# A change to a kernel

A Trainium2 kernel in raw Bass. Each change is traced through the code before it is run; then its result is given, and at the end why.

## The inputs

From the reference program:

~~~python
kernel_name = 'mk_adaln_d1_jaxref_r8_66064e'
_drawn_inputs = setup_inputs
def setup_inputs(seed: int=0):
    np.random.seed(seed)
    _w = jnp.asarray
    def _L0_attn_setup():
        import jax, jax.numpy as jnp
        import numpy as np
        H = 16
        def _split_heads(t):
            B, N, D = t.shape
            return t.reshape(B, N, H, D // H).transpose(0, 2, 1, 3)
        key = jax.random.key(seed)
        ks = jax.random.split(key, 9)
        B, N, D = (4, 512, 128)
        mk = lambda k, shape: jax.random.normal(k, shape, dtype=jnp.float32) * 0.02
        return {'x': jax.random.normal(ks[0], (B, N, D), dtype=jnp.float32), 'Wq': mk(ks[1], (D, D)), 'bq': mk(ks[2], (D,)), 'Wk': mk(ks[3], (D, D)), 'bk': mk(ks[4], (D,)), 'Wv': mk(ks[5], (D, D)), 'bv': mk(ks[6], (D,)), 'Wo': mk(ks[7], (D, D)), 'bo': mk(ks[8], (D,))}
    _L0_attn_in = _L0_attn_setup()
    def _L0_ffn_setup():
        import jax, jax.numpy as jnp
        import numpy as np
        D = 128
        E = 8
        K = 2
        DF = 512
        B, S = (2, 256)
        EPS_LN = 1e-05
        EPS_TOPK = 1e-08
        def _xavier(key, shape, fan_in, fan_out, dtype=jnp.float32):
            bound = float(np.sqrt(6.0 / (fan_in + fan_out)))
            return jax.random.uniform(key, shape, dtype, -bound, bound)
        key = jax.random.key(seed)
        kx, kg, k1, k2 = jax.random.split(key, 4)
        return {'x': jax.random.normal(kx, (B, S, D), jnp.float32), 'gamma': jnp.ones((D,), jnp.float32), 'beta': jnp.zeros((D,), jnp.float32), 'Wg': _xavier(kg, (E, D), D, E), 'bg': jnp.zeros((E,), jnp.float32), 'W1': _xavier(k1, (E, DF, D), D, DF), 'b1': jnp.zeros((E, DF), jnp.float32), 'W2': _xavier(k2, (E, D, DF), DF, D), 'b2': jnp.zeros((E, D), jnp.float32)}
    _L0_ffn_in = _L0_ffn_setup()
    _L0_c = _w((lambda *s: np.random.randn(*s).astype(np.float32) * 0.05)(8, 128))
    _L0_wmod = _w((lambda *s: np.random.randn(*s).astype(np.float32) * 0.05)(128, 6 * 128) * 128 ** (-0.5))
    _d = {'L0_attn_x': _L0_attn_in['x'], 'L0_attn_Wq': _L0_attn_in['Wq'], 'L0_attn_bq': _L0_attn_in['bq'], 'L0_attn_Wk': _L0_attn_in['Wk'], 'L0_attn_bk': _L0_attn_in['bk'], 'L0_attn_Wv': _L0_attn_in['Wv'], 'L0_attn_bv': _L0_attn_in['bv'], 'L0_attn_Wo': _L0_attn_in['Wo'], 'L0_attn_bo': _L0_attn_in['bo'], 'L0_ffn_gamma': _L0_ffn_in['gamma'], 'L0_ffn_beta': _L0_ffn_in['beta'], 'L0_ffn_Wg': _L0_ffn_in['Wg'], 'L0_ffn_bg': _L0_ffn_in['bg'], 'L0_ffn_W1': _L0_ffn_in['W1'], 'L0_ffn_b1': _L0_ffn_in['b1'], 'L0_ffn_W2': _L0_ffn_in['W2'], 'L0_ffn_b2': _L0_ffn_in['b2'], 'L0_c': _L0_c, 'L0_wmod': _L0_wmod}
    _x0 = _d['L0_attn_x']
    _d['L0_attn_x'] = jax.random.normal(jax.random.fold_in(jax.random.key(seed), 1), (8, 512, 128), dtype=_x0.dtype)
    del _x0
    return _d
def setup_inputs(seed=0):
    import zlib
    import numpy as np
    out = dict(_drawn_inputs(seed))
    spreads = {'L0_ffn_gamma': (1.0, 0.2),
     'L0_ffn_beta': (0.0, 0.307),
     'L0_ffn_bg': (0.0, 0.529),
     'L0_ffn_b1': (0.0, 0.526),
     'L0_ffn_b2': (0.0, 0.432)}
    factors = {'L0_attn_Wq': 8.0,
     'L0_attn_bq': 8.0,
     'L0_attn_Wv': 8.0,
     'L0_attn_bv': 8.0,
     'L0_attn_Wo': 8.0,
     'L0_attn_bo': 8.0}
    for name, (base, spread) in spreads.items():
        noise = np.random.default_rng([zlib.crc32(name.encode()), seed]).standard_normal(out[name].shape)
        drawn = base * np.exp(spread * noise) if base else spread * noise
        out[name] = jnp.asarray(drawn.astype(out[name].dtype))
    for name, factor in factors.items():
        out[name] = (out[name] * factor).astype(out[name].dtype)
    return out
~~~

## The kernel

This version passes the check below.

~~~python
from contextlib import ExitStack
import concourse.bass as bass
from concourse import mybir
F32 = mybir.dt.float32
F32R = mybir.dt.float32r
ACT = mybir.ActivationFunctionType
ALU = mybir.AluOpType
AX = mybir.AxisListType
P = 128
NB = 8
NJ = 4
TOK = P * NJ
G = 4
NG = NB // G
HEADS, DH = 16, 8
E = 8
CH = 4
NCH = E * CH
LAG = 3
RING = 4
LEAD = 6
STAGES = 30
STEPS = (NB - 1) * LEAD + STAGES
B_STEP = (NB - 1) * LEAD + 16
EARLY = 1
GATES_STEP = (G - 1) * LEAD + STAGES - 1
EPS_LN = 1e-5
EPS_TOPK = 1e-8
S_QK = (DH ** 0.5) ** (-0.25)
ds = bass.ds
def adaln_block(nc, x, wqv, wo, bqv, bo, gb, wg, bg, w12, b1, b2, c_t, wmod, mod_dram, w_dram, out):
    with ExitStack() as ctx:
        def sb(name, shape, dt=F32):
            return ctx.enter_context(nc.sbuf_tensor(name, shape, dt))
        names = {}
        def sem(name):
            names[name] = ctx.enter_context(nc.semaphore(name))
            return names[name]
        X = sb("X", [P, NB * TOK])
        WH = sb("WH", [P, 2 * E * 512], F32R)
        WL = sb("WL", [P, 2 * E * 512], F32R)
        XH = sb("XH", [P, NB * TOK], F32R)
        XL = sb("XL", [P, NB * TOK], F32R)
        ROWS = sb("ROWS", [P, NB, 5, P])
        HH = sb("HH", [P, RING, TOK], F32R)
        HL = sb("HL", [P, RING, TOK], F32R)
        STAGE = sb("STAGE", [P, 2, 512])
        WQV = sb("WQV", [P, 2, P])
        WO = sb("WO", [P, P])
        WG = sb("WG", [P, E])
        B1 = sb("B1", [P, NCH])
        B2 = sb("B2", [P, E])
        GB = sb("GB", [P, 2])
        BQV = sb("BQV", [64, 2, P], F32R)
        ONESR = sb("ONESR", [P, P], F32R)
        BG = sb("BG", [1, E])
        CT = sb("CT", [P, NB])
        SIL = sb("SIL", [P, 4, NB])
        MODT = sb("MODT", [P, 2, NB])
        IDENT = sb("IDENT", [P, P])
        HMASK = sb("HMASK", [P, HEADS, DH])
        NHALF = sb("NHALF", [P, NJ])
        RANK = sb("RANK", [P, E])
        ST = sb("ST", [P, 3, NB * NJ, 6])
        MV = sb("MV", [P, 3, NB * NJ, 2])
        VE = sb("VE", [P, 3, NB * NJ])
        RSTD = sb("RSTD", [P, 3, NB * NJ])
        NMR = sb("NMR", [P, 3, NB * NJ])
        SM = sb("SM", [P, 2, 3, HEADS * NJ])
        CTX = sb("CTX", [P, G, P])
        RDEN = sb("RDEN", [P, 2, G])
        MS = CTX
        GT = sb("GT", [P, 5, G * NJ, E])
        GS = sb("GS", [P, 8, G * NJ])
        WT = sb("WT", [P, P])
        ARENA = sb("ARENA", [P, 5 * G * TOK])
        def area(k):
            return ARENA[:, k * G * TOK:(k + 1) * G * TOK].rearrange("p (i n) -> p i n", i=G)
        XN, HT, V, EX, PR = (area(k) for k in range(5))
        WMOD = ARENA[:, 4 * G * TOK:4 * G * TOK + 6 * P]
        MOD8 = ARENA[0:NB, 4 * G * TOK + 6 * P:4 * G * TOK + 11 * P].rearrange("p (r n) -> p r n", r=5)
        MAG8 = ARENA[0:NB, 3 * G * TOK:3 * G * TOK + 6 * P].rearrange("p (k r n) -> p k r n", k=3, r=2)
        BRAW = ARENA[0:64, 3 * G * TOK + 6 * P:3 * G * TOK + 8 * P].rearrange("p (k n) -> p k n", k=2)
        BO = ARENA[0:NB, 3 * G * TOK + 8 * P:3 * G * TOK + 9 * P]
        ONES = ARENA[:, 3 * G * TOK + 9 * P:3 * G * TOK + 10 * P]
        HF = HT
        ACC, YW, YT, OT = (XN[:, k, :] for k in range(4))
        WB = ARENA[:, 3 * G * TOK:3 * G * TOK + E * TOK].rearrange("p (e n) -> p e n", e=E)
        bank = [ctx.enter_context(nc.psum_tensor(f"bank{k}", [P, 512], F32)) for k in range(8)]
        ld_x = [sem(f"ld_x{b}") for b in range(NB)]
        ld_mod, ld_qv, ld_small, ld_rows = sem("ld_mod"), sem("ld_qv"), sem("ld_small"), sem("ld_rows")
        ld_w = [sem("ld_w0"), sem("ld_w1")]
        s_const, s_pc, s_zero, s_es, s_sil, s_bqv, s_modp, s_modt, s_mod8p, s_mod8, s_dset, st_mod = (
            sem(n) for n in ("s_const", "s_pc", "s_zero", "s_es", "s_sil", "s_bqv", "s_modp", "s_modt", "s_mod8p",
                             "s_mod8", "s_dset", "st_mod"))
        (s_st, s_mv, s_ve, s_rstd) = ([sem(f"{n}{k}") for k in range(3)] for n in ("s_st", "s_mv", "s_ve", "s_rstd"))
        s_nmr = {k: sem(f"s_nmr{k}") for k in (0, 2)}
        (s_xn1, s_xg, s_xn1t, s_h1, s_q, s_v, s_mx, s_qs, s_vc, s_e, s_sm, s_rc, s_p, s_kx, s_pt, s_ptc, s_ctx, s_ct,
         s_m, s_ms, s_att, s_x1, s_xn2, s_t2, s_h2, s_xn3, s_xn3t, s_xf, s_xh, s_xl, s_lg, s_wt, s_wtc,
         s_r1, s_res) = (sem(n) for n in (
             "s_xn1", "s_xg", "s_xn1t", "s_h1", "s_q", "s_v", "s_mx", "s_qs", "s_vc", "s_e", "s_sm", "s_rc", "s_p",
             "s_kx", "s_pt", "s_ptc", "s_ctx", "s_ct", "s_m", "s_ms", "s_att", "s_x1", "s_xn2", "s_t2", "s_h2",
             "s_xn3", "s_xn3t", "s_xf", "s_xh", "s_xl", "s_lg", "s_wt", "s_wtc", "s_r1", "s_res"))
        s_qc, s_top, s_gz, s_gez, s_gate, s_w = sem("s_qc"), sem("s_top"), sem("s_gz"), sem("s_gez"), sem("s_gate"), sem("s_w")
        s_wh, s_wl = sem("s_wh"), sem("s_wl")
        st_w = [sem("st_w0"), sem("st_w1")]
        s_pre, s_gelu, s_hl, s_used, s_yread, s_acc, s_yt, s_ytt, s_o1, s_res2, st_out = (
            sem(n) for n in ("s_pre", "s_gelu", "s_hl", "s_used", "s_yread", "s_acc", "s_yt", "s_ytt", "s_o1",
                             "s_res2", "st_out"))
        ld_wb = [sem(f"ld_wb{e}") for e in range(E)]
        block = ctx.enter_context(nc.Block())
        x_p = x.rearrange("b (p j) d -> p b (j d)", j=NJ)
        out_p = out.rearrange("b (p j) d -> p b (j d)", j=NJ)
        heads = "p (m k) -> p m k"
        def tok(t, j):
            return t[:, j * P:(j + 1) * P]
        def per_token(t):
            return t.rearrange("p (j d) -> p j d", j=NJ)
        def at_step(t, engine_stages):
            for b in range(NB):
                stage = engine_stages.get(t - b * LEAD)
                if stage is not None:
                    stage(b)
        def first_statistics(t):
            return [t + 1] if t < NB - 1 else []
        def early_chunks(t):
            return range(EARLY * (t - B_STEP), EARLY * (t - B_STEP + 1)) if t >= B_STEP else range(0)
        LATE = EARLY * (STEPS - B_STEP)
        def weights_of_step(t):
            k = (t - 12) // 2
            return [k] if (t - 12) % 2 == 0 and 0 <= k < 2 * E else []
        def xs(b):
            return slice(b * TOK, (b + 1) * TOK)
        @block.sync
        def _(sp):
            sp.dma_start(CT[:], c_t).then_inc(ld_mod, 16)
            sp.dma_start(WMOD, wmod).then_inc(ld_mod, 16)
            for b in range(NB):
                sp.dma_start(X[:, b * TOK:(b + 1) * TOK], x_p[:, b, :]).then_inc(ld_x[b], 16)
            def weight_load(k):
                if k >= 2:
                    sp.wait_ge(s_wl, k - 1)
                sp.dma_start(STAGE[:, k % 2, :], w12[:, k * 512:(k + 1) * 512]).then_inc(ld_w[k % 2], 16)
            def gates_load(e):
                sp.dma_start(per_token(WB[:, e, :]), w_dram[0:1, :, e, :].to_broadcast([P, NJ, P])).then_inc(ld_wb[e], 16)
            weight_load(0)
            weight_load(1)
            sp.wait_ge(s_mod8, 1)
            sp.dma_start(mod_dram, MOD8[:]).then_inc(st_mod, 16)
            sp.wait_ge(st_mod, 16)
            sp.dma_start(ROWS[:], mod_dram.unsqueeze(0).to_broadcast([P, NB, 5, P])).then_inc(ld_rows, 16)
            for k in range(2, 2 * E):
                weight_load(k)
            sp.wait_ge(st_w[0], 16)
            sp.wait_ge(s_ct, NB)
            for e in range(E // 2):
                gates_load(e)
            sp.wait_ge(s_lg, NB)
            sp.wait_ge(s_xl, NB)
            for e in range(E // 2, E):
                gates_load(e)
            sp.wait_ge(st_w[1], 16)
            with sp.Fori(1, NB) as b:
                for e in range(E):
                    sp.wait_ge(s_yread, (b - 1) * E + e + 1)
                    sp.dma_start(per_token(WB[:, e, :]),
                                 w_dram[ds(b, 1), :, e, :].to_broadcast([P, NJ, P])).then_inc(ld_wb[e], 16)
                    if e == 3:
                        sp.wait_ge(s_res2, b)
                        sp.dma_start(out_p[:, ds(b - 1, 1), :], X[:, ds((b - 1) * TOK, TOK)]).then_inc(st_out, 16)
            sp.wait_ge(s_res2, NB)
            sp.dma_start(out_p[:, NB - 1, :], X[:, (NB - 1) * TOK:NB * TOK]).then_inc(st_out, 16)
            sp.wait_ge(st_out, 16 * NB)
        @block.gpsimd
        def _(pool):
            pl = nc.gpsimd
            pl.memset(IDENT[:], 0.0).then_inc(s_pc, 1)
            pl.memset(HMASK[:], S_QK * S_QK).then_inc(s_pc, 1)
            pl.memset(NHALF[:], -0.5).then_inc(s_pc, 1)
            pl.memset(ONES[:], 1.0).then_inc(s_const, 1)
            pool.wait_ge(s_pc, 3)
            pl.affine_select(out=IDENT[:], in_=IDENT[:], compare_op=ALU.not_equal, fill=1.0, base=0,
                             pattern=[[-1, P]], channel_multiplier=1).then_inc(s_const, 1)
            pl.affine_select(out=HMASK[:], in_=HMASK[:], compare_op=ALU.is_ge, fill=0.0, base=0,
                             pattern=[[-DH, HEADS], [0, DH]], channel_multiplier=1).then_inc(s_pc, 1)
            pool.wait_ge(s_pc, 4)
            pl.affine_select(out=HMASK[:], in_=HMASK[:], compare_op=ALU.is_ge, fill=0.0, base=DH - 1,
                             pattern=[[DH, HEADS], [0, DH]], channel_multiplier=-1).then_inc(s_const, 1)
            def rstd(k, b):
                at = slice(b * NJ, (b + 1) * NJ)
                pool.wait_ge(s_mv[k], b + 1)
                pl.tensor_scalar(VE[:, k, at], MV[:, k, at, 1], EPS_LN, None, ALU.add).then_inc(s_ve[k], 1)
                pool.wait_ge(s_ve[k], b + 1)
                pl.tensor_tensor(RSTD[:, k, at], VE[:, k, at], NHALF[:], ALU.pow).then_inc(s_rstd[k], 1)
            def weight_lo(k):
                pool.wait_ge(s_wh, k + 1)
                at = slice(k * 512, (k + 1) * 512)
                pl.tensor_tensor(WL[:, at], STAGE[:, k % 2, :], WH[:, at].bitcast(F32), ALU.subtract).then_inc(s_wl, 1)
            def first_norm(b):
                rstd(0, b)
            def add_bias(b):
                if b == 0:
                    pool.wait_ge(ld_rows, 16)
                xb = per_token(X[:, xs(b)])
                pool.wait_ge(s_xn1, b + 1)
                pl.tensor_tensor(xb, xb, ROWS[:, b:b + 1, 4, :].to_broadcast([P, NJ, P]), ALU.add).then_inc(s_xg, 1)
            def second_norm(b):
                rstd(1, b)
            def scale_norm(b):
                pool.wait_ge(s_xn2, b + 1)
                pl.tensor_tensor(per_token(V[:, b % G, :]), per_token(XN[:, b % G, :]),
                                 ROWS[:, b:b + 1, 2, :].to_broadcast([P, NJ, P]), ALU.mult).then_inc(s_t2, 1)
            def third_norm(b):
                rstd(2, b)
            def residual(b):
                h2 = per_token(V[:, b % G, :])
                pool.wait_ge(s_xn3, b + 1)
                pl.tensor_tensor(h2, h2, ROWS[:, b:b + 1, 3, :].to_broadcast([P, NJ, P]), ALU.mult).then_inc(s_r1, 1)
                pool.wait_ge(s_r1, b + 1)
                pl.tensor_tensor(X[:, xs(b)], X[:, xs(b)], V[:, b % G, :], ALU.add).then_inc(s_res, 1)
            stages = {10: add_bias, 17: second_norm, 19: scale_norm, 21: third_norm, 26: residual}
            first_norm(0)
            for t in range(STEPS):
                at_step(t, stages)
                for b in first_statistics(t):
                    first_norm(b)
                for k in weights_of_step(t):
                    weight_lo(k)
        @block.scalar
        def _(act):
            act.dma_start(WQV[:], wqv).then_inc(ld_qv, 16)
            act.wait_ge(s_zero, 1)
            for part in (0, 32):
                act.dma_start(BRAW[part:part + 1, :, :], bqv).then_inc(ld_qv, 16)
            act.wait_ge(ld_mod, 32)
            nc.scalar.activation(SIL[:, 0, :], CT[:], ACT.Exp, scale=-1.0).then_inc(s_es, 1)
            for dst, src in ((WO[:], wo), (WG[:], wg), (B1[:], b1), (B2[:], b2), (GB[:], gb),
                             (BO[:], bo.to_broadcast([NB, P])), (BG[:], bg)):
                act.dma_start(dst, src).then_inc(ld_small, 16)
            def norm(k, b, src, done):
                act.wait_ge(s_nmr[k], b + 1)
                for j in range(NJ):
                    a = b * NJ + j
                    last = nc.scalar.activation(tok(XN[:, b % G, :], j), tok(src, j), ACT.Identity,
                                                bias=NMR[:, k, a:a + 1], scale=RSTD[:, k, a:a + 1])
                last.then_inc(done, 1)
            def weight_hi(k):
                act.wait_ge(ld_w[k % 2], (k // 2 + 1) * 16)
                nc.scalar.activation(WH[:, k * 512:(k + 1) * 512], STAGE[:, k % 2, :], ACT.Copy).then_inc(s_wh, 1)
            def gates_store(g):
                act.wait_ge(s_wt, g + 1)
                if g > 0:
                    act.wait_ge(st_w[g - 1], 16)
                nc.scalar.activation(WT[:], bank[7][:, 0:P], ACT.Copy).then_inc(s_wtc, 1)
                act.wait_ge(s_wtc, g + 1)
                act.dma_start(w_dram[g * G:(g + 1) * G].rearrange("b j e p -> (b j e) p"), WT[:]).then_inc(st_w[g], 16)
            def first_norm(b):
                if b >= G:
                    act.wait_ge(s_xn3t, b - G + 1)
                norm(0, b, X[:, xs(b)], s_xn1)
            def modulate(b):
                if b == 0:
                    act.wait_ge(s_modt, 1)
                act.wait_ge(s_xn1t, b + 1)
                nc.scalar.activation(HT[:, b % G, :], bank[0][:], ACT.Identity, bias=MODT[:, 1, b:b + 1],
                                     scale=MODT[:, 0, b:b + 1]).then_inc(s_h1, 1)
            def exponentials(b):
                act.wait_ge(s_v, b + 1)
                if b >= G:
                    act.wait_ge(s_res, b - G + 1)
                nc.scalar.activation(V[:, b % G, :], bank[4][:], ACT.Copy).then_inc(s_vc, 1)
                act.wait_ge(s_qs, b + 1)
                nc.scalar.activation(EX[:, b % G, :], EX[:, b % G, :], ACT.Exp).then_inc(s_e, 1)
            def keys(b):
                act.wait_ge(s_p, b + 1)
                nc.scalar.activation(EX[:, b % G, :], PR[:, b % G, :], ACT.Exp, scale=S_QK).then_inc(s_kx, 1)
            def queries(b):
                act.wait_ge(s_pt, b + 1)
                nc.scalar.activation(HT[:, b % G, :], bank[3][:], ACT.Copy).then_inc(s_qc, 1)
                act.wait_ge(s_qc, b + 1)
                nc.scalar.activation(bank[3][:], bank[3][:], ACT.Exp, scale=S_QK,
                                     accum_out=RDEN[:, 0, b % G:b % G + 1]).then_inc(s_ptc, 1)
            def third_norm(b):
                norm(2, b, V[:, b % G, :], s_xn3)
            def experts_input(b):
                if b == 0:
                    act.wait_ge(ld_small, 112)
                act.wait_ge(s_xn3t, b + 1)
                nc.scalar.activation(PR[:, b % G, :], bank[7][:], ACT.Identity,
                                     bias=GB[:, 1:2], scale=GB[:, 0:1]).then_inc(s_xf, 1)
                act.wait_ge(s_xf, b + 1)
                nc.scalar.activation(XH[:, xs(b)], PR[:, b % G, :], ACT.Copy).then_inc(s_xh, 1)
            def gates_exp(g):
                act.wait_ge(s_gz, (g + 1) * G)
                nc.scalar.activation(GT[:, 1, :, :], GT[:, 0, :, :], ACT.Exp).then_inc(s_gez, 1)
            def gelus(b, chunks, first):
                for n in chunks:
                    slot = n % RING
                    done = b * NCH + n
                    act.wait_ge(s_pre, done + 1)
                    if not (first and n < RING):
                        act.wait_ge(s_used, done - RING + 1)
                    if first and n == 0:
                        act.wait_ge(s_att, NB)
                    nc.scalar.activation(HF[:, slot, :], bank[slot][:], ACT.Gelu, bias=B1[:, n:n + 1])
                    nc.scalar.activation(HH[:, slot, :], bank[slot][:], ACT.Gelu,
                                         bias=B1[:, n:n + 1]).then_inc(s_gelu, 1)
                    if first and n == LATE + 1:
                        gates_exp(NG - 1)
                    if first and n == LATE + 15:
                        gates_store(NG - 1)
            stages = {3: first_norm, 5: modulate, 8: exponentials, 10: keys, 11: queries, 24: third_norm,
                      26: experts_input}
            for t in range(STEPS):
                at_step(t, stages)
                if t == GATES_STEP:
                    gates_exp(0)
                if t == GATES_STEP + 7:
                    gates_store(0)
                for k in weights_of_step(t):
                    weight_hi(k)
                gelus(0, early_chunks(t), True)
            gelus(0, range(LATE, NCH), True)
            with act.Fori(1, NB) as b:
                gelus(b, range(NCH), False)
        @block.tensor
        def _(pe):
            mm = nc.tensor.matmul
            pe.wait_ge(ld_mod, 32)
            pe.wait_ge(s_sil, 1)
            for k, col in ((0, 1), (1, 0)):
                last = mm(bank[0][:, k * NB:(k + 1) * NB], WMOD[:, col * P:(col + 1) * P], SIL[:, 3, :],
                          start=True, stop=True)
            last.then_inc(s_modp, 1)
            mm(bank[2][0:NB, :], SIL[:, 3, :], WMOD[:, 2 * P:6 * P], start=True, stop=True).then_inc(s_mod8p, 1)
            pe.wait_ge(s_const, 3)
            pe.wait_ge(s_modt, 1)
            def transposes(dst, src):
                for j in range(NJ):
                    last = nc.tensor.transpose(tok(dst, j), tok(src, j), IDENT[:])
                return last
            def gates_transpose(g):
                pe.wait_ge(s_w, g + 1)
                pe.wait_ge(s_gz, G + 1 if g == 0 else NB)
                nc.tensor.transpose(bank[7][:, 0:P], GT[:, 4, :, :].rearrange("p a e -> p (a e)"),
                                    IDENT[:]).then_inc(s_wt, 1)
            def transpose_first_norm(b):
                pe.wait_ge(s_xn1, b + 1)
                if b > 0:
                    pe.wait_ge(s_h1, b)
                transposes(bank[0], XN[:, b % G, :]).then_inc(s_xn1t, 1)
            def project(b):
                if b == 0:
                    pe.wait_ge(s_mod8, 1)
                    pe.wait_ge(s_bqv, 2)
                    pe.wait_ge(ld_qv, 48)
                pe.wait_ge(s_h1, b + 1)
                for k, done, read in ((0, s_q, s_qs), (1, s_v, s_vc)):
                    acc = bank[2 + 2 * k]
                    if b > 0:
                        pe.wait_ge(read, b)
                    mm(acc[:], ONESR[0:64, :], BQV[:, k:k + 1, :].to_broadcast([64, NJ, P]),
                       start=True, stop=False, skip_group_check=True)
                    for j in range(NJ):
                        last = mm(tok(acc, j), tok(HT[:, b % G, :], j), WQV[:, k, :], start=False,
                                  stop=(j == NJ - 1), skip_group_check=True)
                    last.then_inc(done, 1)
            def transpose_softmax(b):
                pe.wait_ge(s_p, b + 1)
                if b > 0:
                    pe.wait_ge(s_ptc, b)
                transposes(bank[3], PR[:, b % G, :]).then_inc(s_pt, 1)
            def contexts(b):
                pe.wait_ge(s_kx, b + 1)
                pe.wait_ge(s_vc, b + 1)
                if b > 0:
                    pe.wait_ge(s_ct, b)
                for j in range(NJ):
                    last = mm(bank[1][:, 0:P], tok(V[:, b % G, :], j), tok(EX[:, b % G, :], j), start=(j == 0),
                              stop=(j == NJ - 1))
                last.then_inc(s_ctx, 1)
            def context_wo(b):
                if b == 0:
                    pe.wait_ge(ld_small, 112)
                pe.wait_ge(s_ct, b + 1)
                if b > 0:
                    pe.wait_ge(s_ms, b)
                mm(bank[5][:, 0:P], CTX[:, b % G, :], WO[:], start=True, stop=True).then_inc(s_m, 1)
            def attend(b):
                pe.wait_ge(s_ms, b + 1)
                pe.wait_ge(s_ptc, b + 1)
                if b > 0:
                    pe.wait_ge(s_x1, b)
                for j in range(NJ):
                    last = mm(tok(bank[6], j), tok(HT[:, b % G, :], j), MS[:, b % G, :], start=True, stop=True)
                last.then_inc(s_att, 1)
            def transpose_third_norm(b):
                pe.wait_ge(s_xn3, b + 1)
                if b > 0:
                    pe.wait_ge(s_gz, b)
                if b == G + 1:
                    pe.wait_ge(s_wtc, 1)
                transposes(bank[7], XN[:, b % G, :]).then_inc(s_xn3t, 1)
            def logits(b):
                pe.wait_ge(s_xf, b + 1)
                mm(bank[7][:, 0:NJ * E], ONESR[0:1, :].bitcast(F32), BG[:].unsqueeze(1).to_broadcast([1, NJ, E]),
                   start=True, stop=False, skip_group_check=True)
                for j in range(NJ):
                    last = mm(bank[7][:, j * E:(j + 1) * E], tok(PR[:, b % G, :], j), WG[:], start=False,
                              stop=(j == NJ - 1), skip_group_check=True)
                last.then_inc(s_lg, 1)
            def first_product(b, n, first):
                done = b * NCH + n
                e, c = n // CH, n % CH
                if first and n == 0:
                    pe.wait_ge(s_xl, 1)
                if first and c == 0:
                    pe.wait_ge(s_wl, 2 * (e + 1))
                if not (first and n < RING):
                    pe.wait_ge(s_gelu, done - RING + 1)
                w = slice(e * 1024 + c * P, e * 1024 + (c + 1) * P)
                at = ds(b * TOK, TOK)
                mm(bank[n % RING][:], WH[:, w], XH[:, at], start=True, stop=False)
                mm(bank[n % RING][:], WH[:, w], XL[:, at], start=False, stop=False)
                mm(bank[n % RING][:], WL[:, w], XH[:, at], start=False, stop=True).then_inc(s_pre, 1)
            def second_product(b, n, first):
                done = b * NCH + n
                e, c, slot = n // CH, n % CH, n % RING
                y = bank[4 + e % 2]
                if c == 0 and not (first and e < 2):
                    pe.wait_ge(s_yread, b * E + e - 1)
                w = slice(e * 1024 + 512 + c * P, e * 1024 + 512 + (c + 1) * P)
                pe.wait_ge(s_gelu, done + 1)
                mm(y[:], WH[:, w], HH[:, slot, :], start=(c == 0), stop=False)
                mm(y[:], WL[:, w], HH[:, slot, :], start=False, stop=False)
                pe.wait_ge(s_hl, done + 1)
                mm(y[:], WH[:, w], HL[:, slot, :], start=False, stop=(c == CH - 1)).then_inc(s_used, 1)
            def output_transposes(b):
                pe.wait_ge(s_yt, b + 1)
                transposes(bank[6], YT).then_inc(s_ytt, 1)
            def experts(b, chunks, first):
                for n in chunks:
                    first_product(b, n, first)
                    if n >= LAG:
                        second_product(b, n - LAG, first)
                    elif not first:
                        second_product(b - 1, n - LAG + NCH, False)
                    if n == 7 and not first:
                        output_transposes(b - 1)
                    if first and n == LATE + 13:
                        gates_transpose(NG - 1)
            stages = {4: transpose_first_norm, 6: project, 10: transpose_softmax, 11: contexts, 13: context_wo,
                      15: attend, 25: transpose_third_norm, 27: logits}
            for t in range(STEPS):
                at_step(t, stages)
                if t == GATES_STEP + 6:
                    gates_transpose(0)
                experts(0, early_chunks(t), True)
            experts(0, range(LATE, NCH), True)
            pe.wait_ge(s_xl, NB)
            with pe.Fori(1, NB) as b:
                experts(b, range(NCH), False)
            for n in range(NCH - LAG, NCH):
                second_product(NB - 1, n, False)
            output_transposes(NB - 1)
        @block.vector
        def _(dve):
            v = nc.vector
            v.memset(BRAW[:], 0.0).then_inc(s_zero, 1)
            for e in range(E):
                last = v.memset(RANK[:, e:e + 1], float(E - e))
            last.then_inc(s_dset, 1)
            dve.wait_ge(s_es, 1)
            dve.wait_ge(ld_mod, 32)
            v.tensor_scalar(SIL[:, 1, :], SIL[:, 0, :], 1.0, None, ALU.add).then_inc(s_dset, 1)
            dve.wait_ge(s_dset, 2)
            v.reciprocal(SIL[:, 2, :], SIL[:, 1, :]).then_inc(s_dset, 1)
            dve.wait_ge(s_dset, 3)
            v.tensor_tensor(SIL[:, 3, :], CT[:], SIL[:, 2, :], ALU.mult).then_inc(s_sil, 1)
            def stats(k, b, src):
                for j in range(NJ):
                    last = v.bn_stats(ST[:, k, b * NJ + j, :], tok(src, j))
                last.then_inc(s_st[k], 1)
                dve.wait_ge(s_st[k], b + 1)
                for j in range(NJ):
                    last = v.bn_aggr(MV[:, k, b * NJ + j, :], ST[:, k, b * NJ + j, :])
                last.then_inc(s_mv[k], 1)
            def shift(k, b):
                at = slice(b * NJ, (b + 1) * NJ)
                dve.wait_ge(s_rstd[k], b + 1)
                v.scalar_tensor_tensor(out=NMR[:, k, at], in0=MV[:, k, at, 0], scalar=-1.0, in1=RSTD[:, k, at],
                                       op0=ALU.mult, op1=ALU.mult).then_inc(s_nmr[k], 1)
            def modulation_columns():
                dve.wait_ge(s_modp, 1)
                v.tensor_scalar(MODT[:, 0, :], bank[0][:, 0:NB], 1.0, None, ALU.add)
                v.tensor_copy(MODT[:, 1, :], bank[0][:, NB:2 * NB]).then_inc(s_modt, 1)
            def bias_split():
                dve.wait_ge(ld_qv, 48)
                dve.wait_ge(s_const, 1)
                v.tensor_copy(ONESR[:], ONES[:]).then_inc(s_bqv, 1)
                v.tensor_copy(BQV[:], BRAW[:]).then_inc(s_dset, 1)
                dve.wait_ge(s_dset, 4)
                v.tensor_tensor(BQV[32:64, :, :], BRAW[32:64, :, :], BQV[32:64, :, :].bitcast(F32),
                                ALU.subtract).then_inc(s_bqv, 1)
            def modulation_rows():
                dve.wait_ge(s_mod8p, 1)
                v.tensor_copy(MOD8[:, 0:4, :], bank[2][0:NB, :].rearrange("p (r n) -> p r n", r=4)).then_inc(s_dset, 1)
                dve.wait_ge(s_dset, 5)
                g8 = MOD8[:, 0:4:3, :]
                v.scalar_tensor_tensor(out=MAG8[:, 0, :, :], in0=g8, scalar=-1.0, in1=g8, op0=ALU.mult,
                                       op1=ALU.max).then_inc(s_dset, 1)
                v.tensor_scalar(MAG8[:, 1, :, :], g8, 0.0, 2.0, ALU.is_ge, ALU.mult).then_inc(s_dset, 1)
                v.tensor_scalar(MOD8[:, 2, :], MOD8[:, 2, :], 1.0, None, ALU.add).then_inc(s_dset, 1)
                dve.wait_ge(s_dset, 8)
                v.tensor_scalar(MAG8[:, 2, :, :], MAG8[:, 0, :, :], 0.25, None, ALU.max).then_inc(s_dset, 1)
                dve.wait_ge(s_dset, 9)
                v.scalar_tensor_tensor(out=g8, in0=MAG8[:, 1, :, :], scalar=1.0, in1=MAG8[:, 2, :, :],
                                       op0=ALU.subtract, op1=ALU.mult).then_inc(s_dset, 1)
                dve.wait_ge(s_dset, 10)
                dve.wait_ge(ld_small, 112)
                v.tensor_tensor(MOD8[:, 4, :], MOD8[:, 0, :], BO[:], ALU.mult).then_inc(s_mod8, 1)
            z, ez, first_hot, eq, rest = (GT[:, k, :, :] for k in range(5))
            pr, second_hot, w = ez, eq, rest
            top, total, inv, best, rank1, second, rank2, scale = (GS[:, k, :] for k in range(8))
            linked = [0]
            def wide(t):
                return t.unsqueeze(2).to_broadcast([P, G * NJ, E])
            def link(ins):
                linked[0] += 1
                ins.then_inc(s_gate, 1)
                dve.wait_ge(s_gate, linked[0])
            def gates_shift(b):
                at = slice(b % G * NJ, (b % G + 1) * NJ)
                dve.wait_ge(s_lg, b + 1)
                part = bank[7][:, 0:NJ * E].rearrange("p (a e) -> p a e", e=E)
                v.tensor_reduce(top[:, at], part, AX.X, ALU.max).then_inc(s_top, 1)
                dve.wait_ge(s_top, b + 1)
                if b >= G:
                    dve.wait_ge(s_gez, 1)
                v.tensor_tensor(z[:, at, :], part, top[:, at].unsqueeze(2).to_broadcast([P, NJ, E]),
                                ALU.subtract).then_inc(s_gz, 1)
            def gates_softmax(g):
                dve.wait_ge(s_gez, g + 1)
                link(v.tensor_reduce(total, ez, AX.X, ALU.add))
                link(v.reciprocal(inv, total))
                link(v.tensor_tensor(pr, ez, wide(inv), ALU.mult))
            def gates_first(g):
                link(v.tensor_reduce(best, pr, AX.X, ALU.max))
                link(v.tensor_tensor(eq, pr, wide(best), ALU.is_equal))
                link(v.tensor_tensor(eq, eq, RANK[:].unsqueeze(1).to_broadcast([P, G * NJ, E]), ALU.mult))
                link(v.tensor_reduce(rank1, eq, AX.X, ALU.max))
                link(v.tensor_tensor(first_hot, eq, wide(rank1), ALU.is_equal))
            def gates_second(g):
                if g > 0:
                    dve.wait_ge(s_wt, g)
                link(v.scalar_tensor_tensor(out=rest, in0=first_hot, scalar=-2.0, in1=pr, op0=ALU.mult, op1=ALU.add))
                link(v.tensor_reduce(second, rest, AX.X, ALU.max))
                link(v.tensor_tensor(eq, rest, wide(second), ALU.is_equal))
                link(v.tensor_tensor(eq, eq, RANK[:].unsqueeze(1).to_broadcast([P, G * NJ, E]), ALU.mult))
                link(v.tensor_reduce(rank2, eq, AX.X, ALU.max))
                link(v.tensor_tensor(second_hot, eq, wide(rank2), ALU.is_equal))
            def gates_scale(g):
                link(v.tensor_tensor(first_hot, first_hot, second_hot, ALU.add))
                link(v.tensor_tensor(scale, best, second, ALU.add))
                link(v.tensor_scalar(scale, scale, EPS_TOPK, None, ALU.add))
                link(v.reciprocal(scale, scale))
                link(v.tensor_tensor(w, pr, first_hot, ALU.mult))
                v.tensor_tensor(w, w, wide(scale), ALU.mult).then_inc(s_w, 1)
            def first_stats(b):
                dve.wait_ge(ld_x[b], 16)
                stats(0, b, X[:, xs(b)])
            def first_shift(b):
                shift(0, b)
            def head_maxima(b):
                q = bank[2][:].rearrange(heads, k=DH)
                dve.wait_ge(s_q, b + 1)
                v.tensor_reduce(SM[:, b % 2, 0, :], q, AX.X, ALU.max).then_inc(s_mx, 1)
                dve.wait_ge(s_mx, b + 1)
                v.tensor_tensor(EX[:, b % G, :].rearrange(heads, k=DH), q,
                                SM[:, b % 2, 0, :].unsqueeze(2).to_broadcast([P, HEADS * NJ, DH]),
                                ALU.subtract).then_inc(s_qs, 1)
            def head_softmax(b):
                ex = EX[:, b % G, :].rearrange(heads, k=DH)
                dve.wait_ge(s_e, b + 1)
                v.tensor_reduce(SM[:, b % 2, 1, :], ex, AX.X, ALU.add).then_inc(s_sm, 1)
                dve.wait_ge(s_sm, b + 1)
                if b >= 2:
                    dve.wait_ge(s_p, b - 1)
                v.reciprocal(SM[:, b % 2, 2, :], SM[:, b % 2, 1, :]).then_inc(s_rc, 1)
                dve.wait_ge(s_rc, b + 1)
                if b == 0:
                    dve.wait_ge(s_mod8p, 1)
                    dve.wait_ge(st_mod, 16)
                if b >= G:
                    dve.wait_ge(s_lg, b - G + 1)
                    dve.wait_ge(s_xl, b - G + 1)
                v.tensor_tensor(PR[:, b % G, :].rearrange(heads, k=DH), ex,
                                SM[:, b % 2, 2, :].unsqueeze(2).to_broadcast([P, HEADS * NJ, DH]),
                                ALU.mult).then_inc(s_p, 1)
            def mask_context(b):
                dve.wait_ge(s_ctx, b + 1)
                v.tensor_tensor(CTX[:, b % G, :], bank[1][:, 0:P], HMASK[:].rearrange("p m k -> p (m k)"), ALU.mult)
                dve.wait_ge(s_ptc, b + 1)
                v.reciprocal(RDEN[:, 1, b % G:b % G + 1], RDEN[:, 0, b % G:b % G + 1]).then_inc(s_ct, 1)
            def scale_context(b):
                if b == 0:
                    dve.wait_ge(ld_rows, 16)
                dve.wait_ge(s_m, b + 1)
                v.scalar_tensor_tensor(out=MS[:, b % G, :], in0=bank[5][:, 0:P], scalar=RDEN[:, 1, b % G:b % G + 1],
                                       in1=ROWS[:, b, 0, :], op0=ALU.mult, op1=ALU.mult).then_inc(s_ms, 1)
            def add_attention(b):
                dve.wait_ge(s_att, b + 1)
                dve.wait_ge(s_xg, b + 1)
                v.tensor_tensor(X[:, xs(b)], bank[6][:], X[:, xs(b)], ALU.add).then_inc(s_x1, 1)
                dve.wait_ge(s_x1, b + 1)
                stats(1, b, X[:, xs(b)])
            def second_norm(b):
                dve.wait_ge(s_rstd[1], b + 1)
                for j in range(NJ):
                    a = b * NJ + j
                    last = v.tensor_scalar(tok(XN[:, b % G, :], j), tok(X[:, xs(b)], j), MV[:, 1, a, 0:1],
                                           RSTD[:, 1, a:a + 1], ALU.subtract, ALU.mult)
                last.then_inc(s_xn2, 1)
            def shift_norm(b):
                h2 = per_token(V[:, b % G, :])
                dve.wait_ge(s_t2, b + 1)
                v.tensor_tensor(h2, h2, ROWS[:, b:b + 1, 1, :].to_broadcast([P, NJ, P]), ALU.add).then_inc(s_h2, 1)
                dve.wait_ge(s_h2, b + 1)
                stats(2, b, V[:, b % G, :])
            def third_shift(b):
                shift(2, b)
            def input_lo(b):
                dve.wait_ge(s_xh, b + 1)
                v.tensor_tensor(XL[:, xs(b)], PR[:, b % G, :], XH[:, xs(b)].bitcast(F32), ALU.subtract).then_inc(s_xl, 1)
                gates_shift(b)
            def lo(b, n, first):
                slot = n % RING
                done = b * NCH + n
                dve.wait_ge(s_gelu, done + 1)
                if not (first and n < RING):
                    dve.wait_ge(s_used, done - RING + 1)
                v.tensor_tensor(HL[:, slot, :], HF[:, slot, :], HH[:, slot, :].bitcast(F32),
                                ALU.subtract).then_inc(s_hl, 1)
            def gated(b, e, first=False):
                done = b * E + e
                dve.wait_ge(s_used, done * CH + CH)
                dve.wait_ge(ld_wb[e], (b + 1) * 16)
                y = bank[4 + e % 2][:]
                if first and e in (0, 1, E - 1):
                    dve.wait_ge(s_xn3t, (G + e + 1) if e < 2 else NB)
                v.scalar_tensor_tensor(out=ACC if e == 0 else YW, in0=y, scalar=B2[:, e:e + 1], in1=WB[:, e, :],
                                       op0=ALU.add, op1=ALU.mult).then_inc(s_yread, 1)
                if e == 0:
                    return
                dve.wait_ge(s_yread, done + 1)
                if e > 1:
                    dve.wait_ge(s_acc, b * (E - 2) + e - 1)
                if e < E - 1:
                    v.tensor_tensor(ACC, ACC, YW, ALU.add).then_inc(s_acc, 1)
                else:
                    v.tensor_tensor(YT, ACC, YW, ALU.add).then_inc(s_yt, 1)
            def result(b):
                dve.wait_ge(s_ytt, b + 1)
                v.tensor_tensor(OT.rearrange("p (j d) -> p j d", j=NJ), bank[6][:].rearrange("p (j d) -> p j d", j=NJ),
                                ROWS[:, ds(b, 1), 3, :].to_broadcast([P, NJ, P]), ALU.mult).then_inc(s_o1, 1)
                dve.wait_ge(s_o1, b + 1)
                xr = X[:, ds(b * TOK, TOK)]
                v.tensor_tensor(xr, xr, OT, ALU.add).then_inc(s_res2, 1)
            def experts(b, chunks, first):
                for n in chunks:
                    lo(b, n, first)
                    if n % CH == 2 and n > CH:
                        gated(b, n // CH - 1, first)
                    if n == 2 and not first:
                        gated(b - 1, E - 1)
                    if n == 11 and not first:
                        result(b - 1)
                    if first and n == LATE + 4:
                        gates_softmax(NG - 1)
                    if first and n == LATE + 6:
                        gates_first(NG - 1)
                    if first and n == LATE + 8:
                        gates_second(NG - 1)
                    if first and n == LATE + 10:
                        gates_scale(NG - 1)
            stages = {2: first_shift, 7: head_maxima, 9: head_softmax, 12: mask_context,
                      14: scale_context, 16: add_attention, 18: second_norm, 20: shift_norm, 22: third_shift,
                      29: input_lo}
            gates_parts = (gates_softmax, gates_first, gates_second, gates_scale)
            first_stats(0)
            for t in range(STEPS):
                at_step(t, stages)
                for b in first_statistics(t):
                    first_stats(b)
                if t == 2:
                    modulation_columns()
                if t == 3:
                    bias_split()
                if t == 4:
                    modulation_rows()
                if 0 < t - GATES_STEP <= 4:
                    gates_parts[t - GATES_STEP - 1](0)
                experts(0, early_chunks(t), True)
            experts(0, range(LATE, NCH), True)
            dve.wait_ge(s_res, NB)
            with dve.Fori(1, NB) as b:
                experts(b, range(NCH), False)
            gated(NB - 1, E - 1)
            result(NB - 1)
def kernel(**inputs):
    import numpy as _np
    import concourse.bacc as _bacc
    from concourse.bass_utils import run_bass_kernel_spmd as _run
    a = {k: _np.asarray(v) for k, v in inputs.items()}
    d, e, f = P, E, CH * P
    w1 = a["L0_ffn_W1"].transpose(2, 0, 1)
    w2 = a["L0_ffn_W2"].transpose(0, 2, 1).reshape(e, CH, P, d).transpose(2, 0, 1, 3).reshape(P, e, CH * d)
    arrays = {
        "x": a["L0_attn_x"],
        "wqv": _np.stack([a["L0_attn_Wq"], a["L0_attn_Wv"]], axis=1), "wo": a["L0_attn_Wo"],
        "bqv": _np.stack([a["L0_attn_bq"], a["L0_attn_bv"]])[None], "bo": a["L0_attn_bo"].reshape(1, d),
        "gb": _np.stack([a["L0_ffn_gamma"], a["L0_ffn_beta"]], axis=1),
        "wg": a["L0_ffn_Wg"].T, "bg": a["L0_ffn_bg"].reshape(1, e),
        "w12": _np.stack([w1, w2], axis=2).reshape(P, 2 * e * f),
        "b1": a["L0_ffn_b1"].reshape(e * CH, P).T, "b2": a["L0_ffn_b2"].T,
        "c_t": a["L0_c"].T, "wmod": a["L0_wmod"],
    }
    arrays = {k: _np.ascontiguousarray(v) for k, v in arrays.items()}
    nc = _bacc.Bacc("TRN2", target_bir_lowering=False, num_devices=1)
    args = {k: nc.dram_tensor(k, v.shape, F32, kind="ExternalInput").ap() for k, v in arrays.items()}
    mod_dram = nc.dram_tensor("mod_dram", (NB, 5, P), F32).ap()
    w_dram = nc.dram_tensor("w_dram", (NB, NJ, E, P), F32).ap()
    out = nc.dram_tensor("out", (NB, TOK, P), F32, kind="ExternalOutput").ap()
    adaln_block(nc, mod_dram=mod_dram, w_dram=w_dram, out=out, **args)
    r = _run(nc, [arrays], core_ids=[0])
    return r.results[0]["out"]
~~~

## The check

Each version is built for the chip and then run in the instruction-level simulator with its race detector on. The run must end, and the outputs must be finite and agree with the reference within bounds. A version can fail by a data race, a semaphore race, a deadlock, NaN or inf, wrong values, a read of memory that it has not written, or a refusal by the build. The simulator fills memory that was never written with NaN and refuses most reads of bytes that still belong to an earlier tile.

## Change 1, to the kernel above

~~~diff
--- before.py
+++ after.py
@@ -19,7 +19,7 @@
 LAG = 3
 RING = 4
 LEAD = 6
-STAGES = 30
+STAGES = 27
 STEPS = (NB - 1) * LEAD + STAGES
 B_STEP = (NB - 1) * LEAD + 16
 EARLY = 1
@@ -96,10 +96,10 @@
         (s_st, s_mv, s_ve, s_rstd) = ([sem(f"{n}{k}") for k in range(3)] for n in ("s_st", "s_mv", "s_ve", "s_rstd"))
         s_nmr = {k: sem(f"s_nmr{k}") for k in (0, 2)}
         (s_xn1, s_xg, s_xn1t, s_h1, s_q, s_v, s_mx, s_qs, s_vc, s_e, s_sm, s_rc, s_p, s_kx, s_pt, s_ptc, s_ctx, s_ct,
-         s_m, s_ms, s_att, s_x1, s_xn2, s_t2, s_h2, s_xn3, s_xn3t, s_xf, s_xh, s_xl, s_lg, s_wt, s_wtc,
+         s_m, s_ms, s_att, s_x1, s_cen, s_h2, s_xn3, s_xn3t, s_xf, s_xh, s_xl, s_lg, s_wt, s_wtc,
          s_r1, s_res) = (sem(n) for n in (
              "s_xn1", "s_xg", "s_xn1t", "s_h1", "s_q", "s_v", "s_mx", "s_qs", "s_vc", "s_e", "s_sm", "s_rc", "s_p",
-             "s_kx", "s_pt", "s_ptc", "s_ctx", "s_ct", "s_m", "s_ms", "s_att", "s_x1", "s_xn2", "s_t2", "s_h2",
+             "s_kx", "s_pt", "s_ptc", "s_ctx", "s_ct", "s_m", "s_ms", "s_att", "s_x1", "s_cen", "s_h2",
              "s_xn3", "s_xn3t", "s_xf", "s_xh", "s_xl", "s_lg", "s_wt", "s_wtc", "s_r1", "s_res"))
         s_qc, s_top, s_gz, s_gez, s_gate, s_w = sem("s_qc"), sem("s_top"), sem("s_gz"), sem("s_gez"), sem("s_gate"), sem("s_w")
         s_wh, s_wl = sem("s_wh"), sem("s_wl")
@@ -206,10 +206,6 @@
                 pl.tensor_tensor(xb, xb, ROWS[:, b:b + 1, 4, :].to_broadcast([P, NJ, P]), ALU.add).then_inc(s_xg, 1)
             def second_norm(b):
                 rstd(1, b)
-            def scale_norm(b):
-                pool.wait_ge(s_xn2, b + 1)
-                pl.tensor_tensor(per_token(V[:, b % G, :]), per_token(XN[:, b % G, :]),
-                                 ROWS[:, b:b + 1, 2, :].to_broadcast([P, NJ, P]), ALU.mult).then_inc(s_t2, 1)
             def third_norm(b):
                 rstd(2, b)
             def residual(b):
@@ -218,7 +214,7 @@
                 pl.tensor_tensor(h2, h2, ROWS[:, b:b + 1, 3, :].to_broadcast([P, NJ, P]), ALU.mult).then_inc(s_r1, 1)
                 pool.wait_ge(s_r1, b + 1)
                 pl.tensor_tensor(X[:, xs(b)], X[:, xs(b)], V[:, b % G, :], ALU.add).then_inc(s_res, 1)
-            stages = {10: add_bias, 17: second_norm, 19: scale_norm, 21: third_norm, 26: residual}
+            stages = {10: add_bias, 17: second_norm, 19: third_norm, 24: residual}
             first_norm(0)
             for t in range(STEPS):
                 at_step(t, stages)
@@ -309,8 +305,8 @@
                         gates_exp(NG - 1)
                     if first and n == LATE + 15:
                         gates_store(NG - 1)
-            stages = {3: first_norm, 5: modulate, 8: exponentials, 10: keys, 11: queries, 24: third_norm,
-                      26: experts_input}
+            stages = {3: first_norm, 5: modulate, 8: exponentials, 10: keys, 11: queries, 22: third_norm,
+                      24: experts_input}
             for t in range(STEPS):
                 at_step(t, stages)
                 if t == GATES_STEP:
@@ -450,7 +446,7 @@
                     if first and n == LATE + 13:
                         gates_transpose(NG - 1)
             stages = {4: transpose_first_norm, 6: project, 10: transpose_softmax, 11: contexts, 13: context_wo,
-                      15: attend, 25: transpose_third_norm, 27: logits}
+                      15: attend, 23: transpose_third_norm, 25: logits}
             for t in range(STEPS):
                 at_step(t, stages)
                 if t == GATES_STEP + 6:
@@ -614,17 +610,21 @@
                 v.tensor_tensor(X[:, xs(b)], bank[6][:], X[:, xs(b)], ALU.add).then_inc(s_x1, 1)
                 dve.wait_ge(s_x1, b + 1)
                 stats(1, b, X[:, xs(b)])
+            def center(b):
+                dve.wait_ge(s_mv[1], b + 1)
+                for j in range(NJ):
+                    v.scalar_tensor_tensor(out=tok(V[:, b % G, :], j), in0=tok(X[:, xs(b)], j),
+                                           scalar=MV[:, 1, b * NJ + j, 0:1], in1=ROWS[:, b, 2, :],
+                                           op0=ALU.subtract, op1=ALU.mult).then_inc(s_cen, 1)
             def second_norm(b):
                 dve.wait_ge(s_rstd[1], b + 1)
+                dve.wait_ge(s_cen, (b + 1) * NJ)
                 for j in range(NJ):
                     a = b * NJ + j
-                    last = v.tensor_scalar(tok(XN[:, b % G, :], j), tok(X[:, xs(b)], j), MV[:, 1, a, 0:1],
-                                           RSTD[:, 1, a:a + 1], ALU.subtract, ALU.mult)
-                last.then_inc(s_xn2, 1)
-            def shift_norm(b):
-                h2 = per_token(V[:, b % G, :])
-                dve.wait_ge(s_t2, b + 1)
-                v.tensor_tensor(h2, h2, ROWS[:, b:b + 1, 1, :].to_broadcast([P, NJ, P]), ALU.add).then_inc(s_h2, 1)
+                    last = v.scalar_tensor_tensor(out=tok(V[:, b % G, :], j), in0=tok(V[:, b % G, :], j),
+                                                  scalar=RSTD[:, 1, a:a + 1], in1=ROWS[:, b, 1, :],
+                                                  op0=ALU.mult, op1=ALU.add)
+                last.then_inc(s_h2, 1)
                 dve.wait_ge(s_h2, b + 1)
                 stats(2, b, V[:, b % G, :])
             def third_shift(b):
@@ -684,8 +684,8 @@
                     if first and n == LATE + 10:
                         gates_scale(NG - 1)
             stages = {2: first_shift, 7: head_maxima, 9: head_softmax, 12: mask_context,
-                      14: scale_context, 16: add_attention, 18: second_norm, 20: shift_norm, 22: third_shift,
-                      29: input_lo}
+                      14: scale_context, 16: add_attention, 17: center, 18: second_norm, 20: third_shift,
+                      26: input_lo}
             gates_parts = (gates_softmax, gates_first, gates_second, gates_scale)
             first_stats(0)
             for t in range(STEPS):
~~~

### Trace

1. Hunks in order.
 - `STAGES` 30→27. Derived: `STEPS` 72→69, `GATES_STEP` 47→44, `LATE` 14→11; `B_STEP` stays 58.
 - Semaphores: `s_xn2` and `s_t2` go, `s_cen` comes.
 - Pool: `scale_norm` goes (it read `XN` and wrote `V`); stages become 19 `third_norm`, 24 `residual`.
 - ACT: `third_norm` 24→22, `experts_input` 26→24.
 - PE: `transpose_third_norm` 25→23, `logits` 27→25.
 - DVE: new `center` (`X`, `MV`, `ROWS` row 2 → `V`); `second_norm` rewritten in place on `V` with `RSTD` and `ROWS` row 1; `shift_norm` goes.
 - DVE stages: 17 `center`, 18 `second_norm`, 20 `third_shift`, 26 `input_lo`.

2. Names. `s_cen` sits at the same position in the tuple and in the name string, after `s_x1`. One semaphore fewer exists overall. No use of `s_xn2`, `s_t2`, `shift_norm` or `scale_norm` remains in the code or the stage tables.

3. Arithmetic. Before: ((x−mean)·rstd)·ROWS2 + ROWS1. Now `center` gives (x−mean)·ROWS2 and `second_norm` gives that ·rstd + ROWS1. The product is only reordered, so differences are at fp32 rounding. Row 2 still carries the +1 set by `v.tensor_scalar(MOD8[:, 2, :], ..., 1.0, None, ALU.add)`.

4. Operands. `scalar=MV[:, 1, b * NJ + j, 0:1]` and `RSTD[:, 1, a:a + 1]` are [128,1] fp32. `ROWS[:, b, 2, :]` is [128,128], the form `scale_context` already uses. Both tensor inputs start at partition 0, so the different-quadrant hazard for two SBUF inputs in the Trainium skill (VectorE page) does not arise. In-place `V` uses identical patterns, and the op with two tensor inputs has no shifted overlap.

5. Does `center` read anything too early? X: `add_attention` waits `s_x1, b + 1` on the same engine at stage 16. MV: `dve.wait_ge(s_mv[1], b + 1)`, raised by the last of four `bn_aggr` on the in-order Vector queue. ROWS: `scale_context(0)` at t=14 waits `ld_rows, 16`; `center(0)` is at t=17. All inputs are covered.

6. May `center` overwrite V? V[b%4] held the value projection, written by ACT (`s_vc`) and read by PE in `contexts`. DVE passes `dve.wait_ge(s_ctx, b + 1)` in `mask_context(b)` at stage 12, before stage 17. For b=4, ACT's earlier write of slot 0 waits `s_res, 1`, thus the old block's Pool residual is complete. That closes both WAR edges.

7. `s_cen` counts: b=0 raises 1..4 and waits 4; b=3 waits 16; b=7 waits 32. All increments are DVE's, and `center(b+1)` issues at 6b+23, after the wait for b at 6b+18. No foreign increment can satisfy a wait. The Vector-engine page warns that the automatic DRAIN after each op does not make same-engine read-after-write safe; here the full count is waited before `second_norm` reads V.

8. The second write of V: only the last of four ops raises `s_h2`, and the statistics wait `s_h2, b + 1`. The earlier three ops precede it in the strict FIFO. Is this enough for j=0? Each writes a separate column block, and the later op finishing follows the others, as in every `last.then_inc` here that the detector accepts, for example `stats`. The wait covers the group.

9. Removed waits. Pool's `s_xn2` wait ordered Pool after DVE's XN; Pool now reads neither XN nor V until `residual`. That waits `s_xn3, b + 1`, which follows ACT's read of V, which follows `s_nmr[2]`, `s_rstd[2]`, `s_mv[2]`, and therefore DVE's reads of V. It also follows `center`'s reads of X, through `s_cen` and `s_h2`. Pool's ROWS load wait remains in `add_bias(0)`.

10. XN lost its middle writer. Can ACT's `third_norm(b)` overwrite the first norm before PE transposed it? ACT itself waits `s_xn1t, b + 1` in `modulate` at stage 5, ahead of stage 22. Reuse by b+4 waits `s_xn3t, b - G + 1`. ACC and YW on XN slots 0 and 1 still wait `s_xn3t` 5 and 6. Safe without the DVE write.

11. Stage order across engines: DVE 16 → Pool 17 → DVE 18 → Pool 19 → DVE 20 → ACT 22 → PE 23 → ACT 24 → PE 25 → DVE 26; Pool `residual` 24 follows ACT 22. Cross-block: PE 23 of b waits `s_gz, b`, from DVE at 6b+20. ACT `exponentials(b)` at 6b+8 waits a residual at 6b. ACT `first_norm(b)` at 6b+3 waits PE at 6b−1. DVE `head_softmax(b)` at 6b+9 waits `s_lg` from 6b+1 and `s_xl` from 6b+2. Every wait looks at an earlier step, hence no cycle.

12. Last trip: b=7 starts at t=42; `input_lo(7)` falls at 68, the last of 69 steps. No stage is cut off.

13. First gate group. `input_lo(3)` is t=44, and ACT's `gates_exp(0)` at 44 needs `s_gz` 4. DVE's t=44 list begins with b=3, whose inputs come from ACT 42 and PE 43. DVE parts run t=45..48. PE `gates_transpose(0)` at 50 needs `s_gz` 5, from `input_lo(4)` at DVE t=50, again first in its list, fed by ACT 48 and PE 49. ACT `gates_store(0)` at 51 raises `s_wtc`; PE waits for it at b=5, t=53. Bank 7 goes logits(4) at 49, gate transpose at 50, next norm at 53, guarded by `s_gz` and `s_wtc`. Could DVE still read bank 7? `s_gz` 5 says no.

14. Early chunks: n=0..10 at t=58..68, with LATE=11. At t=58 ACT's first gelu waits `s_att, NB`, from PE t=57. `gated(0,0)` at t=64 needs `s_used` 4 from PE's n=6, same step, whose HL(3) came at t=61; `ld_wb[0]` depends on ACT 51 and `s_ct` at 54. `gated(0,1)` at t=68 likewise needs PE n=10. PE 65 and 67, ACT 64 and 66 for b=7 precede `input_lo(7)`.

15. Second gate group, after the loop: ACT n=12 `gates_exp`, DVE n=15, 17, 19, 21, PE n=24, ACT n=26, all within 11..31. `gates_exp(1)` needs `s_gz` 8, done at DVE t=68. WB e≥4 over PR waits `s_lg` and `s_xl` NB, then is used from n=22. DVE n=21 depends on PE n≤21, so PE n=24 waiting `s_w` 2 resolves.

16. Weighing. No fault was met on any of these paths. The riskiest new access is `center` writing V where PE read it as the attention values, closed by `dve.wait_ge(s_ctx, b + 1)` ahead of it on the same queue. The remaining exposure is rounding near a top-2 gate tie, which the reordering makes no likelier than before. The forecast is that the version should pass.

Verdict before the run: it passes the check (chance of passing: 92 in 100).

### Result

The version passed the check.

## Why change 1 passed

A near version failed with a data race:

~~~text
RaceCondition: Single-core race (core 0)
READ(MV) without proper synchronization with prior op WRITE(MV) which is DVE instruction #110, but this READ is only synchronized with DVE instructions through #109.
Prior Instruction I-2316 : DVE BNStatsAggregate wait:S[s_st1]>=1 out=[dt.float32@MV_set+64:[[192, 128], [1, 2]]] in=[dt.float32@ST_set+192:[[576, 128], [1, 6]]] 
[cut]
~~~

From that version to this one:

~~~diff
--- before.py
+++ after.py
@@ -128,6 +128,6 @@
         LATE = EARLY * (STEPS - B_STEP)
         def weights_of_step(t):
-            k = (t - 9) // 4
-            return [k] if (t - 9) % 4 == 0 and 0 <= k < 2 * E else []
+            k = (t - 12) // 2
+            return [k] if (t - 12) % 2 == 0 and 0 <= k < 2 * E else []
         def xs(b):
             return slice(b * TOK, (b + 1) * TOK)
@@ -612,4 +612,5 @@
                 stats(1, b, X[:, xs(b)])
             def center(b):
+                dve.wait_ge(s_mv[1], b + 1)
                 for j in range(NJ):
                     v.scalar_tensor_tensor(out=tok(V[:, b % G, :], j), in0=tok(X[:, xs(b)], j),
~~~

The likeliest break was `center` reading `MV`. The old `second_norm` read it only after `dve.wait_ge(s_rstd[1], b + 1)`, and Pool raises that semaphore after its own wait on `s_mv[1]`. The new `center` runs at stage 17, with no wait for this block's `s_rstd[1]` before its read, so `dve.wait_ge(s_mv[1], b + 1)` must order it. The last of the four `bn_aggr` raises that semaphore.

The near version lacked this line. Its message names a `BNStatsAggregate` that waits `s_st1` >= 1 and writes `MV_set+64`. `MV` has 3·32·2 = 192 elements per partition, so 64 is k=1, entry 0: block 0, j=0. The reader is cut from the message; likely it is `center(0)`, j=0, with `scalar=MV[:, 1, b * NJ + j, 0:1]`. Synchronization reached only #109, likely the last `bn_stats`, covered by the `s_st[1]` wait. The `weights_of_step` difference touches no `MV`.

Rule, from the message and the Trainium skill's VectorE page: same-engine program order does not make a read after write safe. That page also measured that one intervening Vector op removed the staleness, and at least three separate each `bn_aggr` from its `center` reader. Chip harm without the wait is therefore unproven and not run.

The trace in hindsight. The forecast was right. Step 5 decided it, by quoting `dve.wait_ge(s_mv[1], b + 1)` before the `MV` read; step 7 closed the next read after write, through `s_cen`.

Step 11 is false as worded: "Every wait looks at an earlier step". Some look at the same step: `gates_exp(0)` at t=44 waits for `s_gz` 4, which `input_lo(3)` raises at t=44, and `gated(0, 0)` at t=64 needs `s_used` 4 from PE's n=6 in that step. Steps 13 and 14 trace these correctly, so the absence of a cycle stands.

Step 16's "no likelier than before" about gate ties is a guess. The pass settles that doubt for the tested inputs, and it shows no deadlock and no race over bank reuse in the simulator.

To carry over. When a change moves a Vector read of a statistic ahead of the cross-engine wait that used to cover it, check that another wait that covers the statistic's write, or an explicit drain, now stands before the read, even though the writer is on the same engine.
